# A change to a kernel

A Trainium2 kernel in Tile. Each change is traced through the code before it is run; then its result is given, and at the end why.

## The inputs

From the reference program:

~~~python
kernel_name = 'mk_conv_seq_d4_conv_nchw512_0ebaa5'
~~~

The reference program's inputs, by name, type and shape:

~~~text
x: float32 [8, 512, 32, 32]
L0_conv_gn_scale: float32 [512]
L0_conv_gn_bias: float32 [512]
L0_conv_qkv_w: float32 [1536, 512]
L0_conv_qkv_b: float32 [1536]
L0_conv_proj_w: float32 [512, 512]
L0_conv_proj_b: float32 [512]
L0_conv_inl_w: float32 [512, 512]
L0_conv_inl_b: float32 [512]
L1_conv_Wq: float32 [64, 512]
L1_conv_bq: float32 [64]
L1_conv_Wk: float32 [64, 512]
L1_conv_bk: float32 [64]
L1_conv_Wv: float32 [512, 512]
L1_conv_bv: float32 [512]
L2_conv_bias: float32 [512]
L2_conv_up_filter: float32 [12]
L2_conv_down_filter: float32 [12]
L3_conv_router_w: float32 [8, 512]
L3_conv_router_b: float32 [8]
L3_conv_w1: float32 [8, 128, 512, 1, 1]
L3_conv_w2: float32 [8, 128, 128, 3, 3]
L3_conv_w3: float32 [8, 512, 128, 1, 1]
L3_conv_g1: float32 [128]
L3_conv_b1: float32 [128]
L3_conv_m1: float32 [128]
L3_conv_v1: float32 [128]
L3_conv_g2: float32 [128]
L3_conv_b2: float32 [128]
L3_conv_m2: float32 [128]
L3_conv_v2: float32 [128]
L3_conv_g3: float32 [512]
L3_conv_b3: float32 [512]
L3_conv_m3: float32 [512]
L3_conv_v3: float32 [512]
~~~

## The kernel

This version passes the check below. Parts that the changes do not touch are left out, as marked.

~~~python
from contextlib import ExitStack, nullcontext
import concourse.bass as bass
import concourse.tile as tile
from concourse import mybir
from concourse.bass import ts
from concourse.masks import make_identity
from concourse._compat import with_exitstack
F32 = mybir.dt.float32
BF16 = mybir.dt.bfloat16
AF = mybir.ActivationFunctionType
ALU = mybir.AluOpType
AX = mybir.AxisListType
PSUM = bass.MemoryType.PSUM
DRAM = bass.MemoryType.DRAM
P = 128
B, C, H, W = 8, 512, 32, 32
S = H * W
CC = C // P
SC = S // P
HALF = 512
NH = 8
HD = C // NH
NE = 8
NTAP = 12
SQRT2 = 2.0 ** 0.5
UR, UC = 8, 16
IR, IC = 9, 14
OR, OC = 9, 14
EDGE = 3
NT = 8
QR = C // 2
WX = 2 * C + 9 * P
WU = 2 * C + 12 * P
PARTS = ("A11", "A12", "-A22", "S1", "S2", "S3", "S4")
BOUND = 1e20
def tile_conv_sequence(tc: tile.TileContext, a: dict, out: bass.AP):
    redo = tile_sequence(tc, a, out, False)
    with tc.If(redo > 0):
        tile_sequence(tc, a, out, True)
@with_exitstack
def tile_sequence(ctx: ExitStack, tc: tile.TileContext, a: dict, out: bass.AP, shifted: bool):
    nc = tc.nc
    run = "s" if shifted else "u"
    const = ctx.enter_context(tc.tile_pool(name=f"const_{run}", bufs=1))
    big = ctx.enter_context(tc.tile_pool(name=f"big_{run}", bufs=7))
    work = ctx.enter_context(tc.tile_pool(name=f"work_{run}", bufs=2))
    small = ctx.enter_context(tc.tile_pool(name=f"small_{run}", bufs=4))
    spill = ctx.enter_context(tc.tile_pool(name=f"spill_{run}", bufs=1, space=DRAM))
    ps_sc = ctx.enter_context(tc.tile_pool(name=f"ps_sc_{run}", bufs=2, space=PSUM))
    ps_tp = ctx.enter_context(tc.tile_pool(name=f"ps_tp_{run}", bufs=2, space=PSUM))
    ps_mm = ctx.enter_context(tc.tile_pool(name=f"ps_mm_{run}", bufs=2, space=PSUM))
    def big_tile(name, shape):
        return big.tile(shape, F32, tag="big", name=name)
    def bank(pool=None, name="mm"):
        pool = pool or ps_mm
        return pool.tile([P, HALF], F32, tag="bank", name=name)
    def tmp(name, n=HALF):
        if n == HALF:
            return work.tile([P, n], F32, tag="half", name=name, bufs=2)
        return work.tile([P, n], F32, tag="tmp", name=name, bufs=6)
    def sums(name):
        return work.tile([P, S], F32, tag="sums", name=name, bufs=2)
    def load_x(b):
        t = big_tile(f"x_{b}", [P, CC, S])
        for cc in range(CC):
            nc.sync.dma_start(t[:, cc, :], a["x"][b, ts(cc, P), :])
        return t
    x_next = load_x(0)
    ident = const.tile([P, P], F32, name="ident")
    make_identity(nc, ident)
    group_mean = const.tile([P, P], F32, name="group_mean")
# ... lines 72 to 74 left out
    eps = const.tile([P, 1], F32, name="eps")
    nc.vector.memset(eps, 1e-5)
    def load_const(key, pool=const):
        t = pool.tile(list(a[key].shape), F32, name=key, bufs=1)
        nc.gpsimd.dma_start(t, a[key])
        return t
    gn_scale, gn_bias = load_const("gn_scale"), load_const("gn_bias")
    qkv_b, inl_b, proj_b = load_const("qkv_b"), load_const("inl_b"), load_const("proj_b")
    ones = const.tile([P, P], F32, name="ones")
    nc.vector.memset(ones, 1.0)
    seen = const.tile([P, HALF], F32, name="seen")
    nc.vector.memset(seen, 0.0)
    NG = 2 * CC
    seen_sums = const.tile([P, B, 2 * NG], F32, name="seen_sums")
    nc.vector.memset(seen_sums, 0.0)
    v_row = const.tile([P, C], F32, name="v_row")
    qk1_b = const.tile([P, 1], F32, name="qk1_b")
    nc.gpsimd.dma_start(qk1_b[0:HD, :], a["bq"])
    nc.gpsimd.dma_start(qk1_b[HD:P, :], a["bk"])
    row_bias = const.tile([P, C], F32, name="row_bias")
    bias2 = tmp("bias2")
    up_op = const.tile([P, UR * UC], F32, name="up_op")
    up_left_op = const.tile([P, UR * UC], F32, name="up_left_op")
    dn_op = const.tile([P, OR * OC], F32, name="dn_op")
    up63_op = const.tile([P, P], F32, name="up63_op")
    nc.vector.memset(up63_op, 0.0)
    dn63_op = const.tile([P, 3 * W], F32, name="dn63_op")
    def layer2_constants():
# ... lines 103 to 105 left out
        def scratch(name, n):
            used[0] += n
            assert used[0] <= S, used
            return setup[:, used[0] - n : used[0]]
# ... lines 110 to 117 left out
        }
        for name, (pattern, base, per_partition) in counts.items():
            t = counts[name] = scratch(name, pattern[1])
            nc.gpsimd.iota(
                t, [pattern], base=base, channel_multiplier=per_partition,
                allow_small_or_imprecise_dtypes=True,
            )
        taps_up, taps_dn = scratch("taps_up", NTAP), scratch("taps_dn", NTAP)
        nc.gpsimd.dma_start(taps_up, a["up_filter"].partition_broadcast(P))
        nc.gpsimd.dma_start(taps_dn, a["down_filter"].partition_broadcast(P))
        nc.vector.tensor_scalar_mul(taps_up, taps_up, 2.0)
        def wide(t, n):
            return t.unsqueeze(1).to_broadcast([P, n, NTAP])
        def placed(name, idx, taps):
            n = idx.shape[1]
            t = scratch(f"placed_{name}", n)
            at = apart[:, 0 : n * NTAP].rearrange("p (n k) -> p n k", k=NTAP)
            nc.vector.tensor_tensor(
                at, idx.unsqueeze(2).to_broadcast([P, n, NTAP]), wide(tap, n), ALU.is_equal
            )
            nc.vector.tensor_tensor(at, at, wide(taps, n), ALU.mult)
            nc.vector.tensor_reduce(t, at, AX.X, ALU.add)
            return t
        tap, part = counts["tap"], counts["part"]
        def rows_of(name, width):
            row = scratch(f"row_{name}", 1)
            first = counts[f"first_{name}"]
            nc.vector.tensor_scalar(first, first, part, None, ALU.is_le)
            nc.vector.tensor_reduce(row, first, AX.X, ALU.add)
            col = scratch(f"col_{name}", 1)
            nc.vector.scalar_tensor_tensor(col, row, float(-width), part, ALU.mult, ALU.add)
            return row, col
        def tap_index(name, mul, by):
            t = counts[name]
            add = scratch(f"add_{name}", 1)
            nc.vector.tensor_scalar_mul(add, by, float(mul))
            nc.vector.tensor_scalar_add(t, t, add)
            return t
        def outer(op, rows, cols):
            nr, ncol = rows.shape[1], cols.shape[1]
            nc.vector.tensor_tensor(
                op.rearrange("p (r c) -> p r c", c=ncol),
                rows.unsqueeze(2).to_broadcast([P, nr, ncol]),
                cols.unsqueeze(1).to_broadcast([P, nr, ncol]),
                ALU.mult,
            )
        yield
        in_c, in_r = rows_of("in", IR)
        indices = {name: tap_index(name, -2, in_r) for name in ("ur",)}
        indices |= {name: tap_index(name, -2, in_c) for name in ("uc", "ucl")}
        yield
        up_rr, up_cc = rows_of("up", UC)
        indices |= {"dr": tap_index("dr", 1, up_rr), "dc": tap_index("dc", -1, up_cc)}
        yield
        in_c, in_r = rows_of("in63", 3)
        indices |= {
            "ur63": tap_index("ur63", -2, in_r), "uc63": tap_index("uc63", -2, in_c),
            "dr63": counts["dr63"], "dc63": tap_index("dc63", -1, part),
        }
        yield
        rows = {}
        for op, row, col, taps in (
            (up_op, "ur", "uc", taps_up), (up_left_op, "ur", "ucl", taps_up),
            (dn_op, "dr", "dc", taps_dn), (up63_op[:, 0 : 2 * W], "ur63", "uc63", taps_up),
            (dn63_op, "dr63", "dc63", taps_dn),
        ):
            if row not in rows:
                rows[row] = placed(row, indices[row], taps)
                yield
            cols = placed(col, indices[col], taps)
            outer(op, rows[row], cols)
            yield
    ypad = [
        spill.tile([(H + 5) * W, C], F32, name=f"ypad_{run}_{i}", tag=f"ypad_{i}") for i in range(2)
    ]
    rim0 = tmp("rim0")
    nc.gpsimd.memset(rim0, 0.0)
    def late_loads():
        nc.sync.dma_start(v_row, a["v_b"].partition_broadcast(P))
        nc.sync.dma_start(row_bias, a["bv"].partition_broadcast(P))
        nc.sync.dma_start(bias2, a["bias"].partition_broadcast(P))
        for t in ypad:
            nc.sync.dma_start(t[0 : 3 * W], rim0[0 : 3 * W])
            nc.sync.dma_start(t[(H + 3) * W :], rim0[0 : 2 * W])
    pooled = const.tile([P, CC, B], F32, name="pooled")
    router_w = const.tile([P, CC, NE], F32, name="router_w")
    router_b = const.tile([P, NE], F32, name="router_b")
    rw = const.tile([P, B, NE], F32, name="rw")
    mixed = [spill.tile([P, WX], F32, name=f"mixed_{run}_{b}", tag=f"mixed_{b}") for b in range(B)]
    def route(b):
        mean = small.tile([P, CC], F32, tag="mean", bufs=1, name=f"mean_{b}")
        nc.vector.tensor_scalar_mul(mean, pooled[:, :, b], 1.0 / S)
        ps = bank(ps_tp, f"router_{b}")
        for cc in range(CC):
            nc.tensor.matmul(
                ps[:, 0:NE], mean[:, cc : cc + 1].to_broadcast([P, P]), router_w[:, cc, :],
                start=(cc == 0), stop=(cc == CC - 1),
            )
        nc.vector.tensor_add(rw[:, b, :], ps[:, 0:NE], router_b)
        nc.scalar.activation(rw[:, b, :], rw[:, b, :], AF.Sigmoid)
    def premix(b):
        half = NE // 2
        read = big_tile(f"experts_{b}", [P, 2, NE, QR])
        pieces = [(at, min(QR, WX - at)) for at in range(0, WX, QR)]
        views, made = {}, {}
        def load(i):
            at, n = pieces[i]
            if i % 3 < 2:
                views[i] = [read[:, i % 3, ts(h, half), 0:n] for h in range(2)]
                nc.sync.dma_start(read[:, i % 3, :, 0:n], a["experts"][:, :, at : at + n])
                return
            views[i] = [
                sums(f"experts_{b}_{i}_{h}").rearrange("p (e n) -> p e n", e=half)[:, :, 0:n]
                for h in range(2)
            ]
            for h in range(2):
                nc.sync.dma_start(views[i][h], a["experts"][:, ts(h, half), at : at + n])
        for i in range(3):
            load(i)
        yield
        for i, (at, n) in enumerate(pieces):
            lo, hi = views.pop(i)
            def scaled(e):
                for h, t in enumerate((lo, hi)):
                    which = e + half * h
                    nc.scalar.activation(
                        t[:, e, :], t[:, e, :], AF.Copy, scale=rw[:, b, which : which + 1]
                    )
            def added(dst, x, y):
                nc.gpsimd.tensor_add(dst, x, y)
            if i % 2 == 0:
                acc = tmp(f"mix_{b}_{i}")
            dst = acc[:, (i % 2) * QR : (i % 2) * QR + n]
            scaled(0)
            scaled(1)
            added(lo[:, 0:2, :], lo[:, 0:2, :], hi[:, 0:2, :])
            scaled(2)
            added(lo[:, 2, :], lo[:, 2, :], hi[:, 2, :])
            added(lo[:, 0, :], lo[:, 0, :], lo[:, 2, :])
            scaled(3)
            added(lo[:, 3, :], lo[:, 3, :], hi[:, 3, :])
            added(lo[:, 1, :], lo[:, 1, :], lo[:, 3, :])
            added(dst, lo[:, 0, :], lo[:, 1, :])
            if i % 2 == 1 or i == len(pieces) - 1:
                first = at + n - (i % 2 * QR + n)
                nc.gpsimd.dma_start(mixed[b][:, first : at + n], acc[:, 0 : at + n - first])
            if i + 3 < len(pieces):
                load(i + 3)
            yield
    spilled = [spill.tile([C, S], F32, name=f"spill_{run}_{b}", tag=f"spill_{b}") for b in range(B)]
    def row_shifts(name, q, k, dst):
        neg_max = small.tile([P, SC], F32, tag="neg_max", name=f"neg_max_{name}")
        for ic in range(SC):
            ps = ps_sc.tile([P, S], F32, tag="scores", name=f"rows_{name}_{ic}")
            for h in range(2):
                nc.tensor.matmul(
                    ps[:, ts(h, HALF)], q[h][:, ts(ic, P)], k[h], start=True, stop=True
                )
            nc.vector.tensor_reduce(neg_max[:, ic : ic + 1], ps, AX.X, ALU.max, negate=True)
        ps = ps_sc.tile([P, S], F32, tag="scores", name=f"shift_{name}")
        for ic in range(SC):
            nc.tensor.transpose(ps[0:1, ts(ic, P)], neg_max[:, ic : ic + 1], ident)
        for d in dst:
            nc.vector.tensor_copy(d, ps[0:1, :])
    def scores_T(ps, k, q, shift):
        for r in range(2):
            nc.tensor.matmul(ps[r], k[r], q[r], start=True, stop=(shift is None))
        if shift is not None:
            for r in range(2):
                nc.tensor.matmul(
                    ps[r], ones[HD * r : HD * r + 1, :], shift[r], start=False, stop=True
                )
    def channel_stats(b, x):
        stats = sums(f"stats_{b}")[:, 0 : CC * 2 * 6].rearrange(
            "p (c h s) -> p c h s", c=CC, h=2
        )
        mv = small.tile([P, CC, 2], F32, tag="mv", bufs=2, name=f"mv_{b}")
        for cc in range(CC):
            for h in range(2):
                nc.vector.bn_stats(stats[:, cc, h, :], x[:, cc, ts(h, HALF)])
            nc.vector.bn_aggr(mv[:, cc, :], stats[:, cc, :, :].rearrange("p h s -> p (h s)"))
        return mv
    def norm_factors(b, mv):
        mean_c, var_c = mv[:, :, 0], mv[:, :, 1]
        ps = bank(ps_tp, f"gn_mean_{b}")
        nc.tensor.matmul(ps[:, 0:CC], group_mean, mean_c, start=True, stop=True)
        mean = small.tile([P, CC], F32, tag="gmean", bufs=2, name=f"gmean_{b}")
        nc.vector.tensor_copy(mean, ps[:, 0:CC])
        dev = small.tile([P, CC], F32, tag="gdev", bufs=2, name=f"gdev_{b}")
        nc.vector.tensor_sub(dev, mean_c, mean)
        nc.vector.tensor_mul(dev, dev, dev)
        nc.vector.tensor_add(dev, dev, var_c)
        ps = bank(ps_tp, f"gn_var_{b}")
        nc.tensor.matmul(ps[:, 0:CC], group_mean, dev, start=True, stop=True)
        mul = small.tile([P, CC], F32, tag="gmul", bufs=2, name=f"gmul_{b}")
        nc.scalar.activation(mul, ps[:, 0:CC], AF.Sqrt, bias=eps)
        nc.vector.reciprocal(mul, mul)
        nc.vector.tensor_mul(mul, mul, gn_scale)
        add = small.tile([P, CC], F32, tag="gadd", bufs=2, name=f"gadd_{b}")
        nc.vector.tensor_mul(add, mean, mul)
        nc.vector.tensor_sub(add, gn_bias, add)
        return mul, add
    def group_norm(b, x, mul, add):
        h = big_tile(f"h_{b}", [P, CC, S])
        for cc in range(CC):
            nc.vector.tensor_scalar(
                h[:, cc, :], x[:, cc, :], mul[:, cc : cc + 1], add[:, cc : cc + 1],
                ALU.mult, ALU.add,
            )
        return h
    def project(ps, w, col, src, sh):
        for cc in range(CC):
            nc.tensor.matmul(
                ps, w[:, cc, col : col + P], src[:, cc, ts(sh, HALF)],
                start=(cc == 0), stop=(cc == CC - 1),
            )
    stored = {
        key: spill.tile([P, len(PARTS), 2, QR], F32, name=f"stored_{run}_{key}", tag=f"w_{key}")
        for key in ("q", "k", "v", "inl", "proj", "v1")
    }
    def weight(key, b):
        if not b:
            return weight_sums(key, *weight_quarters(key, tmp(f"raw_{key}", S)))
        t = wpool.tile([P, len(PARTS), 2, QR], F32, tag="w", name=f"w_{key}_{b}", bufs=3)
        nc.sync.dma_start(t, stored[key])
        return t
    def weight_quarters(key, raw):
        t = wpool.tile([P, len(PARTS), 2, QR], F32, tag="w", name=f"w_{key}_0", bufs=3)
        src = a["qkv_wT"][:, "qkv".index(key) * C :] if key in "qkv" else a[key + "_wT"]
        raw = raw.rearrange("p (a cc o) -> p a cc o", a=2, o=QR)
        a21, a22 = raw[:, 0], raw[:, 1]
        for dst, i, j in ((t[:, 0], 0, 0), (t[:, 1], 0, 1), (a21, 1, 0), (a22, 1, 1)):
            nc.sync.dma_start(
                dst, src[j * QR : j * QR + QR, i * QR : i * QR + QR].rearrange(
                    "(cc p) o -> p cc o", p=P
                )
            )
        return t, a21, a22
    def weight_sums(key, t, a21, a22, held=None):
        if held is not None:
            for i in (3, 5, 2):
                nc.gpsimd.tensor_copy(t[:, i, 0, 0:1], held)
        nc.gpsimd.tensor_add(t[:, 3], a21, a22)
        nc.gpsimd.tensor_sub(t[:, 4], t[:, 3], t[:, 0])
        nc.gpsimd.tensor_sub(t[:, 5], t[:, 0], a21)
        nc.gpsimd.tensor_sub(t[:, 6], t[:, 1], t[:, 4])
        nc.gpsimd.tensor_scalar(t[:, 2], a22, -1.0, None, ALU.mult)
        nc.gpsimd.dma_start(stored[key], t)
        return t
    def first_sums(t, a21, a22, held):
        nc.vector.tensor_copy(t[:, 3, 0, 0:1], held)
        nc.vector.tensor_add(t[:, 3], a21, a22)
        nc.vector.tensor_sub(t[:, 4], t[:, 3], t[:, 0])
    def first_rest(t, a21, a22):
        nc.vector.tensor_copy(t[:, 5, 0, 0:1], t[:, 4, 0, 0:1])
        nc.vector.tensor_sub(t[:, 5], t[:, 0], a21)
        nc.scalar.mul(t[:, 2], a22, -1.0)
        nc.vector.tensor_sub(t[:, 6], t[:, 1], t[:, 4])
        nc.gpsimd.dma_start(stored["q"], t)
        return t
    def sum_tiles(name):
        made = big_tile(f"T_{name}", [P, 8, HALF])
        at = ((0, 1), (7, 2), (6, 3), (5, 4))
        return [[made[:, i, :] for i in pair] for pair in at]
    def quarter_sum(t, src, cc, which):
        b11, b12 = src[:, cc, 0:HALF], src[:, cc, HALF:S]
        b21, b22 = src[:, cc + 2, 0:HALF], src[:, cc + 2, HALF:S]
        operands = ((b12, b11), (b22, t[0][cc]), (b22, b12), (t[1][cc], b21))
        for i in which:
            nc.vector.tensor_sub(t[i][cc], *operands[i])
    def quarter_sums(name, src):
        t = sum_tiles(name)
        for cc in range(2):
            quarter_sum(t, src, cc, range(4))
        return t
    def product(name, wt, src, sums_of, made, rows=False, within=None):
        banks = {"A": [bank(name=f"{name}_A{u}") for u in range(2)]}
        for key in "XY":
            two = ps_sc.tile([P, S], F32, tag="scores", name=f"{name}_{key}")
# ... lines 397 to 403 left out
        for what, key, part, data in order:
            part = wt[:, PARTS.index(part)]
            if isinstance(data, int):
                data = sums_of[data]
            else:
                data = [data[:, cc] for cc in range(2)]
            opens = what in ("P1", "U2", "C22")
            steps = [(u, s, cc) for u in range(2) for s in range(2 if rows else 1) for cc in range(2)]
            if within is not None and what == "U2":
                steps.sort(key=lambda step: step[2])
            for u, s, cc in steps:
                ps = banks[key][u]
                if rows:
                    at = (2 * u + s) * P
                    dst, lhs, rhs = ps[:, ts(s, QR)], data[cc][:, at : at + P], part[:, cc]
                else:
                    dst, lhs, rhs = ps, part[:, cc, ts(u, P)], data[cc]
                nc.tensor.matmul(
                    dst, lhs, rhs, start=(opens and s == 0 and cc == 0),
                    stop=(cc == 1 and s == rows), skip_group_check=True,
                )
                if within is not None and what == "P1" and (u, cc) == (0, 1):
                    within()
            for u in range(2):
                made(what, u, banks[key][u])
            yield
    def all_of(gen):
        for _ in gen:
            pass
    def pair_tmp(name):
        t = tmp(name, S)
        return [t[:, ts(u, HALF)] for u in range(2)]
    def channels(name, dst, bias):
        keep = {}
        def made(what, u, ps):
# ... lines 439 to 446 left out
            elif what in ("U2", "U3"):
                nc.vector.tensor_add(keep[what][u], ps, keep["P1"][u])
            else:
                at, add, term = {
                    "C22": (dst[:, u + 2, second], hi, "U3"),
# ... lines 452 to 456 left out
    def positions(name, dst, row=None):
        keep = {}
        def made(what, u, ps):
            def at(half, cols):
                return dst[:, 4 * half + 2 * u : 4 * half + 2 * u + 2, ts(cols, QR)]
            def two(t):
                return t.rearrange("p (s o) -> p s o", o=QR)
            def wide(cols):
                return row[:, ts(cols, QR)].unsqueeze(1).to_broadcast([P, 2, QR])
# ... lines 466 to 470 left out
            first = two(keep["P1"][u])
            second = first if row is None else two(keep["P1+"][u])
            if what == "P1":
                if row is None:
                    nc.scalar.copy(first, ps)
                else:
                    nc.vector.tensor_add(first, ps, wide(0))
                    nc.vector.tensor_add(second, ps, wide(1))
            elif what == "C11":
                if row is None:
                    nc.scalar.copy(at(0, 0), ps)
                else:
                    nc.vector.tensor_add(at(0, 0), ps, wide(0))
            elif what in ("U2", "U3"):
                nc.vector.tensor_add(two(keep[what][u]), ps, first if what == "U2" else second)
            else:
                to, term = {
                    "C22": (at(1, 1), two(keep["U3"][u])),
# ... lines 489 to 493 left out
    def inner_step(name, hf):
        keep = {}
        def step(t, c, half):
            dst = hf[:, c, ts(half, HALF)]
            nc.vector.scalar_tensor_tensor(dst, t, 0.1, dst, ALU.mult, ALU.add)
        def tanh(t, ps, c):
            nc.scalar.activation(t, ps, AF.Tanh, bias=inl_b[:, c : c + 1])
        def made(what, u, ps):
# ... lines 502 to 508 left out
            elif what in ("U2", "U3"):
                nc.vector.tensor_add(keep[what][u], ps, keep["P1"][u])
            else:
                term, c = {"C22": ("U3", u + 2), "C21": ("P1", u + 2), "C12": ("U2", u)}[what]
                t = keep[term][u]
# ... lines 514 to 521 left out
    def residual(name, x):
        keep = {}
        def made(what, u, ps):
# ... lines 525 to 536 left out
            if add is None:
                nc.vector.tensor_add(dst, ps, dst)
            else:
                nc.vector.scalar_tensor_tensor(dst, ps, add, dst, ALU.add, ALU.add)
            t = keep["P1"][u]
# ... lines 542 to 549 left out
    def layer0(b, x, norm, w):
# ... lines 551 to 554 left out
        if b == 0:
            w["q"] = first_rest(*held["q"])
            for key in "kv":
                w[key] = weight_sums(key, *held[key], t[3][1][:, 0:1])
        fixed = tc.manual_schedule(engines={mybir.EngineType.Activation, mybir.EngineType.SP}) if b else nullcontext()
        with fixed:
            q = big_tile(f"q_{b}", [P, CC, S])
            parts = product(f"q_{b}", w["q"], h, t, channels(f"q_{b}", q, qkv_b[:, 0:CC]))
            for _ in range(2):
                next(parts)
            mixing = iter(())
            if b:
                mixing = premix(b - 1)
                next(mixing)
                route(b - 1)
            for _ in range(2):
                next(mixing, None)
            all_of(parts)
            if b == 0:
# ... lines 574 to 579 left out
            for _ in range(2):
                next(parts)
            early = small.tile([P, 1], F32, tag="early", bufs=1, name=f"early_{b}")
            tc.keep_in_program_order(nc.scalar.activation(early, eps, AF.Exp))
            for _ in range(3):
                next(mixing, None)
            all_of(parts)
            w["proj"] = weight("proj", b)
            for _ in range(2):
                next(mixing, None)
            v = big_tile(f"v_{b}", [P, SC, C])
            parts = product(f"v_{b}", w["v"], h, t, positions(f"v_{b}", v, v_row), rows=True)
            next(parts)
            all_of(mixing)
            all_of(parts)
            w["v1"] = weight("v1", b)
# ... lines 596 to 609 left out
        def scores(t):
# ... lines 611 to 615 left out
            else:
                pair = ps_sc.tile([P, S], F32, tag="scores", name=f"scores_{b}_{t}")
                ps = [pair[:, ts(r, HALF)] for r in range(2)]
            for r in range(2):
                for c in range(2):
                    nc.tensor.matmul(
                        ps[r][rows[c]],
                        k[rows[r], oc, jc * P + c * HD : jc * P + c * HD + HD],
                        q[rows[r], oc, ts(sh, HALF)],
                        start=True, stop=(shifts is None),
                    )
            if shifts is not None:
                for r in range(2):
                    for c in range(2):
                        nc.tensor.matmul(
                            ps[r][rows[c]], ones[HD * r : HD * r + 1, 0:HD],
                            shifts[HD * r : HD * r + 1, oc, ts(sh, HALF)],
                            start=False, stop=True,
                        )
            e = tmp(f"e_{b}_{t}", S)
            if apart:
                for r in range(2):
                    nc.scalar.activation(e[:, ts(r, HALF)], ps[r], AF.Exp, scale=HD ** -0.5)
            else:
                nc.scalar.activation(e, pair, AF.Exp, scale=HD ** -0.5)
            exps[t] = e
# ... lines 642 to 651 left out
        def weighted(t):
# ... lines 653 to 665 left out
            if jc == SC - 1:
                part = tmp(f"part_{b}_{g}", HALF)
                nc.scalar.copy(part, avs[g][0])
                nc.vector.tensor_add(hf[:, oc, ts(sh, HALF)], avs[g][1], part)
        def totalled(g):
            acc, ps = accs.pop(g), avs.pop(g)[0]
            for r in range(2):
                nc.tensor.matmul(
                    ps[rows[r]], ones[:, 0:HD], acc[:, ts(r, HALF)], start=True, stop=True
                )
            totals[g] = ps
            copies[g] = tmp(f"inv_{b}_{g}", HALF)
        def inverse(g, part):
            at = ts(part, QR)
            nc.vector.reciprocal(copies[g][:, at], totals[g][:, at])
        def scaled(g):
            oc, sh = groups[g]
            dst = hf[:, oc, ts(sh, HALF)]
            nc.vector.tensor_mul(dst, dst, copies[g])
        def copied(g):
            inv = copies.pop(g)
            nc.scalar.activation(
                inv, inv, AF.Copy, accum_out=seen_sums[:, b, NG + g : NG + g + 1]
            )
        def closing(g, at):
            if at == 0:
                totalled(g)
                inverse(g, 0)
            elif at == 1:
                inverse(g, 1)
            elif at == 2:
                scaled(g)
            elif at == 5:
                copied(g)
        lag, steps, last_g = 2, len(groups) * SC, len(groups) - 1
        totals = {}
        engines = mybir.EngineType
        with tc.manual_schedule(engines={engines.PE, engines.DVE, engines.Activation}):
            for i in range(steps + lag):
                if i < steps:
# ... lines 706 to 713 left out
            def last_total():
                quarter_sum(t_hf, hf, 0, (0, 1))
                for at in range(3):
                    closing(last_g, at)
                quarter_sum(t_hf, hf, 1, (0, 1))
                quarter_sum(t_hf, hf, 0, (2, 3))
                quarter_sum(t_hf, hf, 1, (2, 3))
# ... lines 721 to 723 left out
            for _ in range(2):
                next(inner)
            copied(last_g)
        operators = layer2_constants() if b == 0 else iter(())
        next(operators, None)
        all_of(inner)
        for it in (1, 2):
# ... lines 731 to 733 left out
            for i, _ in enumerate(parts):
                for _ in range(2 if i < 4 else 0):
                    next(operators, None)
        all_of(operators)
        if b + 1 < B:
# ... lines 739 to 743 left out
    def layer1(b, x, w, midway):
# ... lines 745 to 748 left out
        v = big_tile(f"v1_{b}", [P, SC, C])
        values = product(f"v1_{b}", w["v1"], x, t_x, positions(f"v1_{b}", v), rows=True)
        next(values)
        for sh in range(2):
            ps = bank(ps_tp, name=f"qk1_{b}_{sh}")
            project(ps, w["qk1"], 0, x, sh)
            keys = ps[HD:P, :].rearrange("d (p r j) -> d p r j", r=2, j=P)
            for r in range(2):
                dst = k[rows[r], 2 * sh : 2 * sh + 2, :]
                if r == 0:
                    nc.vector.tensor_scalar_add(q[rows[r], ts(sh, HALF)], ps[0:HD, :], qk1_b[0:HD, :])
                    nc.vector.tensor_scalar_add(dst, keys[:, :, r, :], qk1_b[HD:P, :])
                else:
                    nc.scalar.activation(
                        q[rows[r], ts(sh, HALF)], ps[0:HD, :], AF.Identity, bias=qk1_b[0:HD, :]
# ... lines 764 to 776 left out
        inv = small.tile([P, SC], F32, tag="inv1", bufs=2, name=f"inv1_{b}")
# ... lines 778 to 796 left out
        def totals(sh):
            acc = accs.pop(sh)
            both = acc[:, 0:HALF]
            nc.vector.tensor_add(both, both, acc[:, HALF:S])
            ps = bank(ps_tp, f"total1_{b}_{sh}")
            for u in range(4):
                nc.tensor.matmul(
                    ps[:, u : u + 1], both[:, ts(u, P)], ones[:, 0:1], start=True, stop=True
                )
            at = slice(4 * sh, 4 * sh + 4)
# ... lines 807 to 809 left out
        for _ in range(2):
            next(values)
        for first in range(0, SC, 2):
            for t in (first, first + 1):
                scores(t)
            next(values)
        all_of(values)
        if b + 1 < B:
# ... lines 818 to 827 left out
        def write(eng, ic, cols):
            eng.dma_start(ypad[b % 2][3 * W + P * ic : 3 * W + P * ic + P, cols], y[:, ic, cols])
# ... lines 830 to 849 left out
    def weighted_rows(b, eT, v, inv, y, written):
# ... lines 851 to 858 left out
        def by_two(op, dst, one, two):
            for h in range(2):
                j = slice(2 * h, 2 * h + 2)
                op(dst[:, j], one[:, j], two[:, j])
        add, sub = nc.vector.tensor_add, nc.vector.tensor_sub
        banks = {"A": [bank(name=f"av1_{b}_A{u}") for u in range(2)]}
        for key in "XY":
            two = ps_sc.tile([P, S], F32, tag="scores", name=f"av1_{b}_{key}")
            banks[key] = [two[:, ts(u, HALF)] for u in range(2)]
        keep = {what: pair_tmp(f"av1_{b}_{what}") for what in ("P1", "U2", "W")}
        def scaled(src, ic, col):
            for i in range(2):
                dst = y[:, ic + i, ts(col, QR)]
                nc.vector.scalar_tensor_tensor(
                    dst, src[:, ts(i, QR)], inv[:, ic + i : ic + i + 1], dst, ALU.mult, ALU.add
                )
        def made(what, u, ps):
# ... lines 876 to 882 left out
            elif what == "W":
                add(w, ps, p1)
            else:
                t, half, col = {"C12": (u2, 0, 1), "C22": (w, 1, 1), "C21": (p1, 1, 0)}[what]
                add(t, ps, t)
# ... lines 888 to 898 left out
        ):
            for u in range(2):
                ps = banks[key][u]
                for s in range(2):
                    for j in range(4):
                        at = (2 * u + s) * P
                        nc.tensor.matmul(
                            ps[:, ts(s, QR)], left[:, j, at : at + P], right[:, j, :],
                            start=(what in ("P1", "U2", "W") and s == 0 and j == 0),
                            stop=(s == 1 and j == 3), skip_group_check=True,
                        )
                made(what, u, ps)
# ... lines 911 to 914 left out
    class Halo:
        def __init__(self, b):
            self.b, self.src, self.pairs = b, ypad[b % 2], {}
            self.last = work.tile([3 * W, C], F32, tag="halo63", name=f"halo63_{b}", bufs=1)
        def tile(self, t):
            if t // 2 not in self.pairs:
                self.pairs[t // 2] = big_tile(f"halo_{self.b}_{t // 2}", [P, 8, C])
            return self.pairs[t // 2][:, 4 * (t % 2) : 4 * (t % 2) + 4, :]
        def read(self, dst, row, col, nr, ncol):
            at = self.src[row * W + col]
            pixels = bass.AP(at.tensor, at.offset, [[C, ncol], [W * C, nr], [1, C]])
            nc.sync.dma_start(dst[0 : ncol * nr], pixels)
        def columns(self, c):
            if c == 0:
                return 0, IC - EDGE, up_left_op
            return 8 * c - 3, IC - EDGE * (c == 3), up_op
        def load(self, t):
            for c in range(4):
                at, n, _ = self.columns(c)
                self.read(self.tile(t)[:, c, :], 4 * t, at, IR, n)
        def load_last(self):
            self.read(self.last, H, 0, 3, W)
    def layer2(b, halo, freed=lambda t: None):
        up = []
        def leak(dst, ps, name):
            t = tmp(f"leak_{name}")[0 : dst.shape[0], :]
            nc.scalar.mul(t, ps, 0.2 * SQRT2)
            nc.vector.scalar_tensor_tensor(dst, ps, SQRT2, t, ALU.mult, ALU.max)
        def upsample(t):
# ... lines 944 to 946 left out
            for c in (0, 2):
# ... lines 948 to 950 left out
                else:
                    pair = ps_sc.tile([P, S], F32, tag="scores", name=f"up_{b}_{t}_{c}")
                    ps = [pair[:, ts(i, HALF)] for i in range(2)]
                for i in range(2):
                    _, n, op = halo.columns(c + i)
                    nc.tensor.matmul(
                        ps[i], op[0 : IR * n, :], halo.tile(t)[0 : IR * n, c + i, :],
                        start=True, stop=True,
                    )
                for i in range(2):
                    leak(up[t][:, c + i, :], ps[i], f"{b}_{t}_{c + i}")
        halves = [slice(0, HD), slice(HD, P)]
        def down_block(rows, cc, first, last, t, c, opens, closes):
            r0, r1 = max(4 * t - 3, 0), min(4 * t + 5, H - 1)
            c0, c1 = max(8 * c - 3, 0), min(8 * c + 10, W - 1)
            k = P - UC if t == 0 else P
            op = dn_op[0:k].rearrange("p (r c) -> p r c", c=OC)
            for s, part in enumerate(halves):
                nc.tensor.matmul(
                    rows[part, r0 - first : r1 + 1 - first, c0 : c1 + 1],
                    up[t][0:k, c, ts(2 * cc + s, HD)],
                    op[:, r0 - 4 * t + 3 : r1 + 4 - 4 * t, c0 - 8 * c + 3 : c1 + 4 - 8 * c],
                    start=opens, stop=closes, skip_group_check=True,
                )
        def downsample(first, last, ts_):
            ends = last == H - 1
            banks = [bank((ps_mm, ps_tp)[cc // 2], f"dn_{b}_{cc}_{first}") for cc in range(CC)]
            for late in range(2):
                for cc in range(CC):
                    rows = banks[cc].rearrange("p (h w) -> p h w", w=W)
                    for t in ts_[-1:] if late else ts_[:-1]:
                        for c in range(4):
                            down_block(
# ... lines 984 to 989 left out
        def evicted(cc, ps, rows, first, ends):
            zr = z[:, cc, :].rearrange("p (h w) -> p h w", w=W)
            for s, part in enumerate(halves if ends else ()):
                nc.tensor.matmul(
                    ps[part, (29 - first) * W : (32 - first) * W],
                    up63[:, ts(2 * cc + s, HD)], dn63_op,
                    start=False, stop=True, skip_group_check=True,
                )
            if first == 0:
                nc.scalar.copy(zr[:, 0:14, :], rows[:, 0:14, :])
            elif first == 9:
                nc.vector.tensor_add(zr[:, 9:14, :], rows[:, 0:5, :], zr[:, 9:14, :])
                nc.vector.tensor_copy(zr[:, 14:22, :], rows[:, 5:13, :])
            else:
                nc.vector.tensor_add(zr[:, 17:22, :], rows[:, 0:5, :], zr[:, 17:22, :])
                nc.scalar.copy(zr[:, 22:32, :], rows[:, 5:15, :])
                nc.vector.tensor_reduce(pooled[:, cc, b : b + 1], z[:, cc, :], AX.X, ALU.add)
                if b + 1 < B:
                    nc.sync.dma_start(spilled[b][ts(cc, P), :], z[:, cc, :])
        with tc.manual_schedule(engines={mybir.EngineType.PE}):
            for t in range(3):
                upsample(t)
# ... lines 1012 to 1018 left out
            ps = bank(ps_tp, name=f"up_{b}_63")
            nc.tensor.matmul(ps, up63_op[0 : 3 * W, :], halo.last, start=True, stop=True)
            up63 = tmp(f"up63_{b}")
            leak(up63, ps, f"{b}_63")
            freed(6)
            downsample(17, 31, (5, 6, 7))
        return z
    with tc.tile_pool(name=f"weights_{run}", bufs=1) as wpool:
        w = {}
        held = {"q": weight_quarters("q", tmp("raw_q", S))}
        raw = big_tile("raw_kv", [P, 2, S])
        for i, key in enumerate("kv"):
            held[key] = weight_quarters(key, raw[:, i, :])
        w["qk1"] = wpool.tile([P, CC, P], F32, name="w_qk1")
# ... lines 1033 to 1046 left out
            def midway():
                if not last:
                    stats.append(channel_stats(b + 1, x_next))
# ... lines 1050 to 1053 left out
    pool3 = ctx.enter_context(tc.tile_pool(name=f"layer3_{run}", bufs=2))
    def load_z(b):
        t = big_tile(f"z3_{b}", [P, CC, S])
        for cc in range(CC):
            nc.sync.dma_start(t[:, cc, :], spilled[b][ts(cc, P), :])
        return t
    bn = []
    for i in (1, 2, 3):
        g, be, m, v = (load_const(f"{c}{i}", pool3) for c in "gbmv")
# ... lines 1063 to 1068 left out
    rim = pool3.tile([P, H + 2, W + 2], F32, bufs=1, name="rim")
    nc.gpsimd.memset(rim, 0.0)
    def load_weights(b):
        wt = pool3.tile([P, WU], F32, tag="weights", name=f"weights_{b}")
        u = wt[:, C : C + 12 * P].rearrange("p (y s o) -> p y s o", y=3, s=4)
        for dst, first, last in (
            (wt[:, 0:C], 0, C),
            (u[:, :, 0:3, :], C, C + 9 * P),
            (wt[:, C + 12 * P :], C + 9 * P, WX),
        ):
            src = mixed[b][:, first:last]
            if first == C:
                src = src.rearrange("p (y s o) -> p y s o", y=3, s=3)
            nc.sync.dma_start(dst, src)
        return wt
    def transform_weights(b):
        u = wts[b][:, C : C + 12 * P].rearrange("p (y s o) -> p y s o", y=3, s=4)
        g0, g1, g2, even = (u[:, :, i, :] for i in range(4))
        nc.scalar.mul(g1, g1, 0.5)
        nc.vector.tensor_add(even, g0, g2)
        nc.vector.scalar_tensor_tensor(even, even, 0.5, g1, ALU.mult, ALU.subtract)
        nc.vector.scalar_tensor_tensor(g1, g1, 2.0, even, ALU.mult, ALU.add)
    def out_of_bounds():
        within = tmp("within")
        nc.vector.tensor_scalar(within, seen, BOUND, None, ALU.is_le)
        count = small.tile([P, 1], F32, tag="count", name="count")
        nc.vector.tensor_reduce(count, within, AX.X, ALU.add)
        columns = seen_sums.rearrange("p b g -> p (b g)")
        nc.vector.tensor_scalar(columns, columns, BOUND, None, ALU.is_le)
        count0 = small.tile([P, 1], F32, tag="count0", name="count0")
        nc.vector.tensor_reduce(count0, columns, AX.X, ALU.add)
        nc.vector.tensor_add(count, count, count0)
        return count
    def counted(count):
        ps = bank(ps_tp, "within")
        nc.tensor.matmul(ps[0:1, 0:1], count, ones[:, 0:1], start=True, stop=True)
        redo = small.tile([P, 1], mybir.dt.int32, tag="redo", name="redo")
        nc.vector.tensor_scalar(redo[0:1, :], ps[0:1, 0:1], P * (HALF + B * 2 * NG) - 0.5, None, ALU.is_lt)
        return nc.values_load(redo[0:1, 0:1], min_val=0, max_val=1)
    def c1(b, g):
        ps = bank(ps_tp, name=f"c1_{b}_{g}")
        project(ps, wts[b][:, 0:C].rearrange("p (cc o) -> p cc o", o=P), 0, zs[b], g)
        nc.scalar.activation(
            rim[:, 1 + 16 * g : 17 + 16 * g, 1 : W + 1],
            ps.rearrange("p (h w) -> p h w", w=W),
            AF.Relu, bias=bn[0][1], scale=bn[0][0],
        )
    def spread(b):
        d = [rim[:, :, k : k + W - 1 : 2] for k in range(4)]
        t = pool3.tile([P, 4, (H + 2) * W // 2], F32, tag="spread", bufs=1, name=f"spread_{b}")
        to = [t[:, i, :].rearrange("p (h w) -> p h w", w=W // 2) for i in range(4)]
        nc.vector.tensor_add(to[1], d[1], d[2])
        nc.vector.tensor_sub(to[3], d[3], d[1])
        nc.vector.tensor_sub(to[2], d[2], d[1])
        nc.vector.tensor_sub(to[0], d[0], d[2])
        return t
    def c2(b, ps, i, start, stop):
        slot = (0, 1, 3, 2)[i]
        for ky in range(3):
            at = C + (4 * ky + slot) * P
            nc.tensor.matmul(
                ps, wts[b][:, at : at + P], spreads[b][:, i, 16 * ky : 16 * ky + HALF],
                start=(start and ky == 0), stop=(stop and ky == 2), skip_group_check=True,
            )
    def c3(b, h2):
        z = zs[b]
        banks = []
        for oc in range(CC):
            if oc == 2:
                banks.append([bank(ps_tp, f"c3_{b}_{oc}_{i}") for i in range(2)])
            else:
                pair = ps_sc.tile([P, S], F32, tag="scores", name=f"c3_{b}_{oc}")
                banks.append([pair[:, ts(i, HALF)] for i in range(2)])
                banks[oc].append(pair)
        def multiply(oc, i):
            at = C + 12 * P + oc * P
            nc.tensor.matmul(
                banks[oc][i], wts[b][:, at : at + P], h2[:, ts(i, HALF)], start=True, stop=True
            )
        def finish(oc):
            scale, bias = bn[2][0][:, oc : oc + 1], bn[2][1][:, oc : oc + 1]
            parts = 2 if b + 1 == B and oc == CC - 1 else 1
            n = S // parts
            for part in range(parts):
                dst = z[:, oc, ts(part, n)]
                apart = dst.rearrange("p (n i) -> p i n", i=2)
                if oc == 2:
                    for i in (1, 0):
                        nc.vector.scalar_tensor_tensor(
                            apart[:, i], banks[oc][i], scale, apart[:, i], ALU.mult, ALU.add
                        )
                else:
                    pair = banks[oc][2].rearrange("p (i n) -> p i n", i=2)
                    nc.vector.scalar_tensor_tensor(
                        apart, pair[:, :, ts(part, n // 2)], scale, apart, ALU.mult, ALU.add
                    )
                nc.scalar.activation(dst, dst, AF.Relu, bias=bias)
                nc.sync.dma_start(out[b, ts(oc, P), ts(part, n)], dst)
        for i in (1, 0):
            for oc in range(2):
                multiply(oc, i)
                if i == 0:
                    finish(oc)
        for oc in (2, 3):
            for i in (1, 0):
                multiply(oc, i)
            finish(oc)
    wts, zs, spreads = {}, {}, {}
    def freed(t):
        if t == 4:
            zs[0] = load_z(0)
            wts[0] = load_weights(0)
    zs[B - 1] = layer2(B - 1, halo, freed)
    redo = count = None
    with tc.manual_schedule(engines={mybir.EngineType.PE}):
        transform_weights(0)
        for g in range(2):
            c1(0, g)
        spreads[0] = spread(0)
        mixing = premix(B - 1)
        route(B - 1)
        for b in range(B):
            more = b + 1 < B
            if more:
                if b + 2 < B:
                    zs[b + 1] = load_z(b + 1)
                wts[b + 1] = load_weights(b + 1)
            main, odd = (bank(name=f"c2_{b}_{i}") for i in range(2))
            one, two = tmp(f"one_{b}"), tmp(f"two_{b}")
            h2 = tmp(f"h2_{b}", S)
            c2(b, main, 1, True, False)
            nc.scalar.copy(one, main)
            c2(b, odd, 3, True, True)
            if more:
                c1(b + 1, 0)
            c2(b, main, 2, False, False)
            nc.scalar.copy(two, main)
            nc.vector.scalar_tensor_tensor(one, one, 2.0, two, ALU.mult, ALU.subtract)
            nc.vector.tensor_add(one, odd, one)
            nc.scalar.activation(
                h2[:, ts(1, HALF)], one, AF.Relu, bias=bn[1][1], scale=bn[1][0]
            )
            if more:
                c1(b + 1, 1)
                transform_weights(b + 1)
            c2(b, main, 0, False, True)
            nc.scalar.activation(
                h2[:, ts(0, HALF)], main, AF.Relu, bias=bn[1][1], scale=bn[1][0]
            )
            if more:
                spreads[b + 1] = spread(b + 1)
            c3(b, h2)
            for _ in range(2 if b < 5 else 0):
                next(mixing, None)
            if shifted:
                continue
            if b == 5:
                count = out_of_bounds()
            elif b == 6:
                redo = counted(count)
    return redo
def _layout(inp):
    import numpy as np
    def chunks(v):
        return v.reshape(-1, P).T
    def row(v):
        return v.reshape(-1)
    got = {
        "x": inp["x"].reshape(B, C, S),
        "gn_scale": chunks(inp["L0_conv_gn_scale"]),
        "gn_bias": chunks(inp["L0_conv_gn_bias"]),
        "qkv_wT": inp["L0_conv_qkv_w"].T,
        "qkv_b": chunks(inp["L0_conv_qkv_b"]),
        "v_b": row(inp["L0_conv_qkv_b"][2 * C :]),
        "proj_wT": inp["L0_conv_proj_w"].T,
        "proj_b": chunks(inp["L0_conv_proj_b"]),
        "inl_wT": inp["L0_conv_inl_w"].T,
        "inl_b": chunks(inp["L0_conv_inl_b"]),
        "q1_wT": inp["L1_conv_Wq"].T,
        "k1_wT": inp["L1_conv_Wk"].T,
        "v1_wT": inp["L1_conv_Wv"].T,
        "bq": inp["L1_conv_bq"].reshape(HD, 1),
        "bk": inp["L1_conv_bk"].reshape(HD, 1),
        "bv": row(inp["L1_conv_bv"]),
        "bias": row(inp["L2_conv_bias"]),
        "up_filter": row(inp["L2_conv_up_filter"]),
        "down_filter": row(inp["L2_conv_down_filter"]),
        "router_wT": inp["L3_conv_router_w"].T,
        "router_b": row(inp["L3_conv_router_b"]),
    }
    w1 = inp["L3_conv_w1"].reshape(NE, P, CC, P).transpose(3, 0, 2, 1).reshape(P, NE, C)
    w2 = inp["L3_conv_w2"].transpose(2, 0, 3, 4, 1).reshape(P, NE, 9 * P)
    w3 = inp["L3_conv_w3"].reshape(NE, C, P).transpose(2, 0, 1)
    got["experts"] = np.concatenate([w1, w2, w3], axis=2)
    for i in (1, 2, 3):
        for c in "gbmv":
            got[f"{c}{i}"] = chunks(inp[f"L3_conv_{c}{i}"])
    return {k: np.ascontiguousarray(v) for k, v in got.items()}
def kernel(**inputs):
    import numpy as _np
    import concourse.bacc as _bacc
    import concourse.tile as _tile
    from concourse import mybir as _mybir
    from concourse.bass_utils import run_bass_kernel_spmd as _run
    nc = _bacc.Bacc("TRN2", target_bir_lowering=False, num_devices=1)
    arrays, args = {}, {}
    for name, v in _layout({k: _np.asarray(v) for k, v in inputs.items()}).items():
        arrays[f"in_{name}_dram"] = v
        args[name] = nc.dram_tensor(
            f"in_{name}_dram", v.shape, _mybir.dt.from_np(v.dtype), kind="ExternalInput"
        ).ap()
    out = nc.dram_tensor("out_0_dram", (B, C, S), F32, kind="ExternalOutput").ap()
    with _tile.TileContext(nc) as tc:
        tile_conv_sequence(tc, args, out)
    r = _run(nc, [arrays], core_ids=[0])
    return r.results[0]["out_0_dram"].reshape(B, C, H, W)
~~~

## The check

Each version is built for the chip and then run in the instruction-level simulator with its race detector on. The run must end, and the outputs must be finite and agree with the reference within bounds. A version can fail by a data race, a semaphore race, a deadlock, NaN or inf, wrong values, a read of memory that it has not written, or a refusal by the build. The simulator fills memory that was never written with NaN and refuses most reads of bytes that still belong to an earlier tile. Tile gives a tile its slot at its first write; tiles of one tag take their slots in the order in which the code first writes them, while other ready work may be reordered; a deadlock over slots is found when the kernel is built.

## Change 1, to the kernel above

~~~diff
--- before.py
+++ after.py
@@ -215,7 +215,7 @@
             )
         nc.vector.tensor_add(rw[:, b, :], ps[:, 0:NE], router_b)
         nc.scalar.activation(rw[:, b, :], rw[:, b, :], AF.Sigmoid)
-    def premix(b):
+    def premix(b, halves=False):
         half = NE // 2
         read = big_tile(f"experts_{b}", [P, 2, NE, QR])
         pieces = [(at, min(QR, WX - at)) for at in range(0, WX, QR)]
@@ -246,10 +246,12 @@
             def added(dst, x, y):
                 nc.gpsimd.tensor_add(dst, x, y)
             if i % 2 == 0:
-                acc = tmp(f"mix_{b}_{i}")
+                acc = tmp(f"mix_{b}_{i}", S if halves else HALF)
             dst = acc[:, (i % 2) * QR : (i % 2) * QR + n]
             scaled(0)
             scaled(1)
+            if halves:
+                yield
             added(lo[:, 0:2, :], lo[:, 0:2, :], hi[:, 0:2, :])
             scaled(2)
             added(lo[:, 2, :], lo[:, 2, :], hi[:, 2, :])
@@ -1180,13 +1182,15 @@
             wts[0] = load_weights(0)
     zs[B - 1] = layer2(B - 1, halo, freed)
     redo = count = None
-    with tc.manual_schedule(engines={mybir.EngineType.PE}):
+    engines = mybir.EngineType
+    with tc.manual_schedule(engines={engines.PE, engines.DVE, engines.Activation}):
         transform_weights(0)
         for g in range(2):
             c1(0, g)
+        mixing = premix(B - 1, halves=True)
+        next(mixing)
+        route(B - 1)
         spreads[0] = spread(0)
-        mixing = premix(B - 1)
-        route(B - 1)
         for b in range(B):
             more = b + 1 < B
             if more:
@@ -1198,6 +1202,8 @@
             h2 = tmp(f"h2_{b}", S)
             c2(b, main, 1, True, False)
             nc.scalar.copy(one, main)
+            for _ in range(2):
+                next(mixing, None)
             c2(b, odd, 3, True, True)
             if more:
                 c1(b + 1, 0)
@@ -1217,9 +1223,8 @@
             )
             if more:
                 spreads[b + 1] = spread(b + 1)
+            next(mixing, None)
             c3(b, h2)
-            for _ in range(2 if b < 5 else 0):
-                next(mixing, None)
             if shifted:
                 continue
             if b == 5:
~~~

### Trace

1. The diff, hunk by hunk.
 - `premix(b, halves=False)`: new flag; the call `premix(b - 1)` in layer0 keeps the default.
 - `acc = tmp(..., S if halves else HALF)`: tag "tmp" (6 slots) instead of "half" (2 slots) for the last image.
 - A second `yield` per piece, after `scaled(0)` and `scaled(1)`.
 - The tail's `manual_schedule` fixes PE, DVE and Activation, where it fixed PE alone.
 - `premix(B - 1, halves=True)`, one `next`, then `route(B - 1)`, now before `spread(0)`. Touches tag "big" (experts_7), "sums", one ps_tp bank, `rw[:, 7]`.
 - In the loop: two `next` after the copy into `one`, one before `c3`; the two after `c3` with `b < 5` go.

2. Does the generator still finish before its result is loaded? WX = 1024 + 1152 = 2176 and QR = 256, so there are 9 pieces, the last of 128 columns. Yields with halves: 1 + 2·9 = 19. Call 1 is the one before the loop. Piece i is complete at call 2i + 3: piece 0 at call 3 (b = 0), piece 4 at call 11, piece 8 at call 19. After trip b the number of calls is 4 + 3b, which gives 4, 7, 10, 13, 16, 19. Call 19 is therefore the one before `c3(5)`. The reader is `wts[b + 1] = load_weights(b + 1)` at b = 6, for image 7. Every store `nc.gpsimd.dma_start(mixed[b][:, first : at + n], ...)` is traced before that, and the DRAM tile carries the dependency. Later calls use `next(mixing, None)` and do nothing. With `shifted`, the `continue` comes after all three calls, so the second run mixes too.

3. Are rows of `mixed[7]` left unwritten or written twice? For odd i, `first = at + n - (QR + n)` is the start of the previous piece and the width is 512. For i = 8, which is even and last, first = at = 2048 and the width is 128. The stores are 0:512, 512:1024, 1024:1536, 1536:2048 and 2048:2176. `dst` in the S-wide tile still ends at 512 at most, and only written columns are stored. Closed.

4. Is state lost across the new yield? `lo`, `hi`, `dst`, `acc` and `n` are locals of the generator frame, and `scaled` reads `lo` and `hi` from that frame. The next trip of the loop rebinds them only after the second yield. The arithmetic and its grouping are the same as before, so the values do not move.

5. Who writes `rw[:, 7]` before `scaled(0)`? Call 1 only runs `load(0..2)`. `route(7)` follows, with the add and the Sigmoid; `scaled(0)` of piece 0 runs in call 2, inside trip b = 0. The scale operand is thus written before it is read. `route` itself reads `pooled[:, :, 7]`, written by the `tensor_reduce` in `evicted` for the last rows, before the block begins. Some lines of evicted's caller are left out, but that write is printed.

6. Fixing DVE and Activation in program order can deadlock only if a first write in program order needs a slot whose holder is still to be used later in that order. Tags "half", "tmp", "sums" and "big" in turn, since SP and Pool remain free.
 - "half", 2 slots: `one` and `two` of each trip, last used by the h2 activation and by `scalar_tensor_tensor(one, one, 2.0, two, ...)`. Had acc stayed here, it would have lived across trips beside them; with width S it does not. `within` at b = 5 comes after `one` and `two` of that trip are dead.
 - "tmp", 6 slots of S: h2_b, dead after c3(b), and one acc pair, or two while a store drains. At most three live. No new bytes, as the tag already has S-wide tiles.
 - "sums", 2 slots: piece 2's two tiles, then piece 5's, loaded by `load(i + 3)` after piece 2's adds; then piece 8's. Two live at once, never three. The slices of `read` are reused the same way: load(3) rewrites slice 0 after piece 0's adds.
 - "big", 7 slots: z of image 7, experts_7, z3_b and z3_(b+1), so four. experts_7 now precedes z3_1; it waits at worst for layer2's tiles, whose readers are all earlier in the code.

7. The PSUM tags in the same order. ps_mm: `main` and `odd`; `main(b)` is last read by the h2 activation and `odd` by the DVE add, both before the next trip's matmuls. ps_tp: c1(0,0), c1(0,1), then the router bank, whose slot is freed by c1(0,0)'s Relu, earlier on Activation. Then c1(1,0), c1(1,1), and the two banks of oc = 2 in c3, then "within" at b = 6. ps_sc: pairs for oc 0, 1, 3; `finish(0)` is before the multiplies of oc 3. Each release is earlier in the code than the need for it.

8. Does a fixed engine wait on something later in another fixed queue? Trip b = 0: Activation copies `main` to `one`, then runs scaled(0) to scaled(3) for piece 0, waiting only on the expert DMAs and the Sigmoid. PE goes on with `odd` and c1(1,0), whose Relu stands behind the scalings but needs nothing after it. `copy(two, main)` follows c2(main, 2). Rim: `spread(0)` reads it on DVE before c1(1,0) writes it in code order. The tile "spread" has one slot: `spread(b + 1)` comes after `c2(b, main, 0)`, the last reader of spreads[b]. All edges run forward in the code.

9. Trip 5 is a middle case: call 17 ends piece 7, call 18 opens piece 8, call 19 ends it, then c3(5) and `out_of_bounds`. Trip 6: `counted` writes `redo` on DVE, and `values_load` follows in code, so any fixed queue reading it waits only on an earlier write. In trip 7 `more` is false and nothing mixes.

10. Could the repeated read and rewrite of `main` collide in its bank? Copy, then c2(main, 2) into the same bank: Tile orders same-bank pairs of two engines by their dependencies, and neither order nor flags changed. The Trainium skill states that a matmul without first_mm adds where the written bit is set; only `c2(b, main, 1, True, False)` opens the group, and the two banks are separate tiles, so the sums keep their meaning.

11. Names: `engines` in tile_sequence does not clash, since the printed use in layer0 assigns its own local. No operand changes engine or memory: Pool still adds SBUF tiles only.

12. The riskiest new access is the accumulator held across trips with three engines fixed; `acc = tmp(..., S if halves else HALF)` closes it, and the call count of step 2 closes the early read of mixed[7]. The omitted lines of layer2 stand earlier in the code. No fault was found; the forecast is a pass.

Verdict before the run: it passes the check (chance of passing: 88 in 100).

### Result

The version passed the check.

## Why change 1 passed

A near version deadlocked:

~~~text
DeadlockException: Deadlock detected!
Tile weights_2_20171 (needed by I-20172, InstDMACopy from kernel.py::1084) is waiting for a slot of tag 'weights' of pool 'layer3_u' (bufs=2); all of that tag's slots are held by weights_0_19840, weights_1_20072.
Tile experts_7_5_0_20246 (needed by I-20248, InstDMACopy from kernel.py::234) is waiting for a slot of tag 'sums' of pool 'work_u' (bufs=2); all of that tag's slots are held by experts_7_2_0_20049, experts_7_2_1_20050.
[cut]
~~~

From that version to this one:

~~~diff
--- before.py
+++ after.py
@@ -247,5 +247,5 @@
                 nc.gpsimd.tensor_add(dst, x, y)
             if i % 2 == 0:
-                acc = tmp(f"mix_{b}_{i}")
+                acc = tmp(f"mix_{b}_{i}", S if halves else HALF)
             dst = acc[:, (i % 2) * QR : (i % 2) * QR + n]
             scaled(0)
~~~

The place most likely to break is the accumulator's slot once Activation is held in program order. Tag "half" has `bufs=2`. Had acc stayed there, its first writes in trip 0 would run `one_0`, mix_7_0 (the adds of call 3), then `two_0`. `two_0` finds both slots taken. `one_0` is still to be read by `scalar_tensor_tensor(one, one, 2.0, two, ...)`, which needs `two_0`. mix_7_0 is freed only by the store after piece 1, whose `scaled(0)` stands in call 4, behind `nc.scalar.copy(two, main)` in the fixed Activation order. That is a cycle.

`acc = tmp(f"mix_{b}_{i}", S if halves else HALF)` moves acc to tag "tmp" with six slots, so "half" serves only `one` and `two` in this trip.

The near version differs by this one line. Its printed message shows waits that fit a stop in trip 0: `weights_0` is still held, though c3(0) reads it last, and piece 2's "sums" tiles are held because its scaling comes in trip 1. The wait on "half" is likely in the cut part. The deciding rule, slots given at first write in code order, comes from the stated check and the code.

On a chip. No chip run of this version is shown, and a pass in the simulator leaves that open.

The trace in hindsight. The forecast was right. Step 6 decided it: "Had acc stayed here, it would have lived across trips beside them; with width S it does not", which is the line that separates the near version. It did not run the near cycle by hand. Recounted: 19 yields, piece i complete at call 2i + 3, 4 + 3b calls after trip b, so call 19 falls before `c3(5)`, ahead of `load_weights` for image 7 at b = 6. The pass settles at the build the doubts over slots in steps 6 to 8, and in the simulator the early read of mixed[7] in step 2. Steps 5 and 12 touched layer2 lines left out, and step 5 rested on printed lines of `evicted`.

To carry over. When a change fixes an engine's program order and spreads a generator over loop trips, list, for each tag, the tiles in first-write order, and check that, where all slots are held, at least one holder can be freed without an instruction queued behind the waiting write.
